# A change to a kernel

A Trainium2 kernel in Tile. Each change is traced through the code before it is run; then its result is given, and at the end why.

## The kernel

This version passes the check below.

~~~python
import math
from contextlib import ExitStack
import concourse.bass as bass
import concourse.tile as tile
from concourse import mybir
from concourse.bass import ds
from concourse.masks import make_identity
from concourse._compat import with_exitstack
F32 = mybir.dt.float32
I32 = mybir.dt.int32
I16 = mybir.dt.int16
BF16 = mybir.dt.bfloat16
U8 = mybir.dt.uint8
AF = mybir.ActivationFunctionType
OP = mybir.AluOpType
AX = mybir.AxisListType
ENG = mybir.EngineType
PSUM = bass.MemoryType.PSUM
P = 128
S = 64
V = 32
V3 = 3 * V
D = S + V3
TB = 5
BG = 25
EG = BG * TB * P
BT = 3
EB = BT * P
W = 16
Q = 4
KB = 4
SIDE = KB * BT
CT = 2 * SIDE
AHEAD = 3 * CT
NF = 4
OWN = 68
BATCH = 16
EVERY = 2
MARGIN = 128
NO = 16
NWT = 224
NPR = 2 * S + 3 * V3
ROWS = 4 * W
CYC = [(i, (i + 1) % 3, (i + 2) % 3) for i in range(3)]
PIECE = {k: n for n, k in enumerate(
    ("w2a", "w2b", "D0", "D1", "D2", "C0", "C1", "C2", "w1a", "w1b", "B0", "B1", "B2"))}
@with_exitstack
def gnn_kernel(
    ctx: ExitStack,
    tc: tile.TileContext,
    x,
    xs_t,
    xv_t,
    attr,
    src,
    dst,
    dst_b,
    ea,
    es_t,
    lin1_ws,
    lin1_wv,
    fc_w1,
    fc_w2,
    sc_ws,
    sc_wv,
    lin2_ws,
    lin2_wv,
    out,
):
    nc = tc.nc
    N = x.shape[0]
    NT = attr.shape[1]
    NP = NT * P
    G = src.shape[0]
    GT = src.shape[2]
    TT = G * GT
    NB = -(-TT // BT)
    RATE = round(N / NB)
    assert NP >= N - 1 + W
    consts = ctx.enter_context(tc.tile_pool(name="consts", bufs=1))
    dram = ctx.enter_context(tc.tile_pool(name="dram", bufs=1, space=bass.MemoryType.DRAM))
    h_tab = dram.tile([N, D], F32, name="h_tab")
    bounds = dram.tile([1, NB], I32, name="bounds")
    of_tile = dram.tile([1, NB * BT], I32, name="of_tile")
    least = dram.tile([1, 1], I32, name="least")
    in_order = ctx.enter_context(ExitStack())
    in_order.enter_context(tc.manual_schedule(
        engines={ENG.PE, ENG.DVE, ENG.Activation, ENG.Pool, ENG.SP}))
    rel = consts.tile([P, TT], I16, name="rel")
    rows = consts.tile([1, NB], I32, name="rows")
    early = consts.tile([1, 1], F32, name="early")
    zero = consts.tile([P, 1], F32, name="zero")
    nc.vector.memset(zero, 0.0)
    ones = consts.tile([1, P], F32, name="ones")
    nc.vector.memset(ones, 1.0)
    again = consts.tile([1, 1], I32, name="again")
    redo = consts.tile([1, 1], I32, name="redo")
    loads = ctx.enter_context(tc.tile_pool(name="loads", bufs=2))
    ends = ctx.enter_context(ExitStack())
    ends_pool = ends.enter_context(tc.tile_pool(name="ends", bufs=1))
    def quads(halves):
        out = []
        for t in range(0, max(halves), 2):
            out.append([(half, u) for u in range(t, t + 2) for half in range(2) if u < halves[half]])
        return out
    chunks = [(c, (SIDE, SIDE)) for c in range(0, TT - CT + 1, CT)]
    left = len(chunks) * CT
    if left < TT:
        assert BT <= TT - left < 2 * BT
        chunks.append((left, (BT, TT - left - BT)))
    def tile_of(c, half, u):
        t0, halves = chunks[c]
        return t0 + half * halves[0] + u
    steps = []
    for c, (_, halves) in enumerate(chunks):
        for i, slots in enumerate(quads(halves)):
            steps.append((c, i, [(tile_of(c, half, u), half, u) for half, u in slots]))
    slot_of = {}
    for _, _, tiles in steps:
        for t, _, _ in tiles:
            slot_of[t] = len(slot_of)
    aheads = {}
    def ahead(t):
        a0 = t // AHEAD * AHEAD
        if a0 not in aheads:
            n = min(AHEAD, TT - a0)
            idx = loads.tile([P, AHEAD], I32, name="idx")
            eat = loads.tile([P, AHEAD, 4], F32, name="eat")
            k = 0
            while k < n:
                g, u = divmod(a0 + k, GT)
                m = min(n - k, GT - u)
                nc.sync.dma_start(idx[:, k:k + m], src[g][:, u:u + m])
                nc.sync.dma_start(eat[:, k:k + m].rearrange("p t k -> p (t k)"),
                                  ea[g].rearrange("p t k -> p (t k)")[:, 4 * u:4 * (u + m)])
                k += m
            aheads[a0] = a0, idx, eat
        return aheads[a0]
    def index(t):
        a0, idx, _ = ahead(t)
        return idx[:, t - a0:t - a0 + 1]
    def by_slots(out, of, n, f):
        m = n // CT
        for u in range(SIDE if m else 0):
            o, i = out[:, 2 * u:2 * u + 1], of[:, u:u + 1]
            f(bass.AP(tensor=o.tensor, offset=o.offset,
                      ap=[o.ap[0], [CT * o.ap[1][0], m], [o.ap[1][0], 2], *o.ap[2:]]),
              bass.AP(tensor=i.tensor, offset=i.offset,
                      ap=[i.ap[0], [CT * i.ap[1][0], m], [SIDE * i.ap[1][0], 2], *i.ap[2:]]),
              u // BT, m)
        return m * CT
    def blocks_of(j):
        c, k = divmod(j, KB)
        n = -(-chunks[c][1][0] // BT)
        return 2 * KB * c + k, 2 * KB * c + n + k
    def in_pairs(a):
        return a.rearrange("o (c k h) -> o h c k", k=KB, h=2)
    ess = {}
    def load_chunk(c, queue=nc.sync):
        if c in ess:
            return
        t0, halves = chunks[c]
        es = ess[c] = loads.tile([2 * S, SIDE * P], F32, name="es")
        for half, n in enumerate(halves):
            to = es[half * S:(half + 1) * S]
            e0 = (t0 + half * halves[0]) * P
            queue.dma_start(to[:, :n * P], es_t[:, e0:e0 + n * P])
    ident = consts.tile([P, P], F32, name="ident")
    make_identity(nc, ident)
    iota_i = consts.tile([P, W], I32, name="iota_i")
    nc.gpsimd.iota(iota_i, pattern=[[1, W]], base=0, channel_multiplier=0)
    eps = consts.tile([P, 1], F32, name="eps")
    nc.vector.memset(eps, 1e-5)
    w1 = consts.tile([2 * S, 2 * S], F32, name="w1")
    nc.vector.memset(w1, 0.0)
    w2 = consts.tile([2 * S, 2, NWT], F32, name="w2")
    nc.vector.memset(w2, 0.0)
    l2 = consts.tile([P, 11, V3], F32, name="l2")
    nc.vector.memset(l2, 0.0)
    share = ends_pool.tile([1, NB], I32, name="share")
    even = NB // (2 * KB) * 2 * KB
    U = 4
    dt = ends_pool.tile([P, TT], I32, name="dt")
    base_f = ends_pool.tile([1, NB], F32, name="base_f")
    assert N % 4 == 0
    QN = N // 4
    CH = U * P
    starts = list(range(0, QN, CH))
    with tc.tile_pool(name="nodes", bufs=len(starts)) as nodes, tc.tile_pool(
        name="nodes_ps", bufs=6, space=PSUM
    ) as nps, tc.tile_pool(name="z_ps", bufs=2, space=PSUM) as zps:
        loaded = []
        def load(c0):
            cn = min(CH, QN - c0)
            xw = nodes.tile([P, 2, 2, CH], F32, name="xw")
            xz = nodes.tile([P, CH], F32, name="xz")
            for k, m in enumerate((xs_t, xv_t)):
                nc.sync.dma_start(xw[:, k, :, :cn],
                                  bass.AP(tensor=m.tensor, offset=m[0:1, c0:c0 + 1].offset,
                                          ap=[[2 * QN, P], [QN, 2], [1, cn]]))
            z = xv_t[2 * V:2 * V + 1, c0:c0 + 1]
            nc.sync.dma_start(xz[:, :cn], bass.AP(tensor=z.tensor, offset=z.offset,
                                                  ap=[[QN, P], [1, cn]]))
            loaded.append((c0, cn, xw, xz))
        load(starts[0])
        def spread(w, ap):
            return bass.AP(tensor=w.tensor, offset=w.offset, ap=[*ap, [1, w.shape[1]]])
        ws = ends_pool.tile([P, S], F32, name="ws")
        nc.scalar.dma_start(ws, spread(lin1_ws, [[S, S], [0, 2]]))
        wv = ends_pool.tile([P, V], F32, name="wv")
        for i in range(2):
            nc.scalar.dma_start(wv[i * S:(i + 1) * S], spread(lin1_wv, [[V, V], [0, 2]]))
        wz = ends_pool.tile([P, V], F32, name="wz")
        nc.scalar.dma_start(wz, spread(lin1_wv, [[V, V], [0, 4]]))
        NQ = -(-QN // P)
        at_q = ends_pool.tile([P, 4, NQ], F32, name="at_q")
        for q in range(4):
            t0, s = divmod(q * QN, P)
            nc.gpsimd.dma_start(at_q[:P - s, q], attr[s:, t0:t0 + NQ])
            if s:
                m = min(NQ, NT - t0 - 1)
                assert m == NQ or P - s >= QN - (NQ - 1) * P
                nc.gpsimd.dma_start(at_q[P - s:, q, :m], attr[:s, t0 + 1:t0 + 1 + m])
        nc.gpsimd.iota(share[:, :even], pattern=[[2 * KB * RATE, even // (2 * KB)], [RATE, KB], [KB * RATE, 2]],
                       base=0, channel_multiplier=0)
        nc.gpsimd.iota(share[:, even:], pattern=[[RATE, NB - even]], base=even * RATE, channel_multiplier=0)
        for c0 in starts[1:3]:
            load(c0)
        nc.scalar.dma_start(dt[0:1], dst[0:1])
        at = consts.tile([P, NT], F32, name="at")
        nc.scalar.dma_start(at, attr)
        for c0 in starts[3:]:
            load(c0)
        l1s = consts.tile([P, 2, S], F32, name="l1s")
        l1v = consts.tile([P, 2, 2, V], F32, name="l1v")
        l1z = consts.tile([P, 4, V], F32, name="l1z")
        halves = ends_pool.tile([P, 2], F32, name="halves")
        sides = ends_pool.tile([P, 2, 2], F32, name="sides")
        quarter = ends_pool.tile([P, 4], F32, name="quarter")
        nc.vector.tensor_reduce(halves, ident.rearrange("p (r h) -> p h r", h=2), AX.X, OP.add)
        nc.vector.tensor_scalar_mul(halves, halves, 1.0 / math.sqrt(S))
        nc.vector.tensor_mul(l1s, ws[:, None, :].to_broadcast([P, 2, S]),
                             halves[:, :, None].to_broadcast([P, 2, S]))
        nc.vector.tensor_reduce(sides, ident.rearrange("p (i r h) -> p h i r", i=2, h=2), AX.X, OP.add)
        nc.vector.tensor_scalar_mul(sides, sides, 1.0 / math.sqrt(V))
        nc.vector.tensor_mul(l1v, wv[:, None, None, :].to_broadcast([P, 2, 2, V]),
                             sides[:, :, :, None].to_broadcast([P, 2, 2, V]))
        nc.vector.tensor_reduce(quarter, ident.rearrange("p (c q) -> p q c", q=4), AX.X, OP.add)
        nc.vector.tensor_scalar_mul(quarter, quarter, 1.0 / math.sqrt(V))
        nc.vector.tensor_mul(l1z, wz[:, None, :].to_broadcast([P, 4, V]),
                             quarter[:, :, None].to_broadcast([P, 4, V]))
        scales = []
        def scale(most):
            for m, by in scales[:most]:
                nc.vector.tensor_scalar_mul(m, m, by)
            del scales[:most]
        def block_diagonal(name, w, n, scale, queue=nc.scalar):
            k = w.shape[0]
            m = consts.tile([n * k, n * k], F32, name=name)
            nc.vector.memset(m, 0.0)
            for i in range(n):
                queue.dma_start(m[i * k:(i + 1) * k, i * k:(i + 1) * k], w)
            if scale != 1.0:
                scales.append((m, scale))
            return m
        index(0)
        raw = ends_pool.tile([2 * S, NWT], F32, name="raw")
        for half in range(2):
            r = slice(half * S, (half + 1) * S)
            nc.sync.dma_start(w1[r, r], fc_w1)
            nc.sync.dma_start(raw[r], fc_w2)
        def bases():
            firsts = dt[0:1, 0:(even - 1) * BT + 1:BT].rearrange("o (c h k) -> o h c k", k=KB, h=2)
            for half in range(2):
                nc.vector.tensor_copy(in_pairs(rows[:, :even])[:, half], firsts[:, half])
            nc.vector.tensor_copy(rows[:, even:], dt[0:1, even * BT:(NB - 1) * BT + 1:BT])
            nc.vector.tensor_copy(base_f, rows)
            nc.vector.tensor_sub(share, rows, share)
            nc.vector.tensor_reduce(early, share, AX.X, OP.min)
            nc.vector.tensor_scalar(early, early, -float(MARGIN), None, op0=OP.is_lt)
        for c0, cn, xw, xz in loaded:
            if c0 == 3 * CH:
                bases()
            ht = nodes.tile([P, 4, U, D], F32, name="ht", bufs=3)
            pz = zps.tile([P, U, 4, V], F32, name="pz")
            b0 = c0 // P
            nb = -(-cn // P)
            for u in range(nb):
                c = slice(u * P, min(cn, (u + 1) * P))
                n = c.stop - c.start
                ps = nps.tile([P, 2, 2, 2, S], F32, name="hp")
                for s in range(2):
                    for k, m in enumerate((l1s.rearrange("p h c -> p (h c)"),
                                           l1v.rearrange("p h i c -> p (h i c)"))):
                        nc.tensor.matmul(ps[:n, :, s, k], xw[:, k, s, c], m, start=True, stop=True)
                nc.vector.tensor_mul(
                    ht[:n, :, u, :P], ps[:n].rearrange("p h s k c -> p (h s) (k c)"),
                    at_q[:n, :, b0 + u, None].to_broadcast([n, 4, P]))
                nc.tensor.matmul(pz[:n, u].rearrange("p q c -> p (q c)"), xz[:, c],
                                 l1z.rearrange("p q c -> p (q c)"), start=True, stop=True)
            n = min(cn, P)
            assert cn == nb * P or nb == 1
            nc.vector.tensor_mul(
                ht[:n, :, :nb, P:], pz[:n, :nb].rearrange("p u q c -> p q u c"),
                at_q[:n, :, b0:b0 + nb, None].to_broadcast([n, 4, nb, V]))
            for q in range(4):
                r0 = q * QN + c0
                (nc.sync if cn < CH else nc.gpsimd).dma_start(
                    h_tab[r0:r0 + cn, :].rearrange("(u p) d -> p u d", p=n), ht[:n, q, :nb])
    lo_ps = ends.enter_context(tc.tile_pool(name="lo_ps", bufs=1, space=PSUM))
    lo = lo_ps.tile([P, -(-NB // 512) * 512], F32, name="lo")
    for b0 in range(0, NB, 512):
        b1 = min(NB, b0 + 512)
        nc.tensor.matmul(lo[:, b0:b1], ones, base_f[:, b0:b1], start=True, stop=True)
    load_chunk(0, nc.gpsimd)
    nc.gpsimd.dma_start(dt, dst)
    half_at = consts.tile([P, NT], F32, name="half_at")
    nc.vector.tensor_scalar_mul(half_at, at, 0.5)
    iota = consts.tile([P, W], F32, name="iota")
    nc.vector.tensor_copy(iota, iota_i)
    for half in range(2):
        r = slice(half * S, (half + 1) * S)
        at_c = 0
        for a, b in ((64, 128), (0, 64), (192, 224), (160, 192), (128, 160)):
            nc.vector.tensor_scalar_mul(w2[r, half, at_c:at_c + b - a], raw[r, a:b], 1.0 / math.sqrt(64))
            at_c += b - a
    scs = consts.tile([S, V3], F32, name="scs")
    nc.sync.dma_start(scs, sc_ws)
    scv = block_diagonal("scv", sc_wv, 3, 1.0 / math.sqrt(V), nc.sync)
    al_s = 0.25 / math.sqrt(96)
    al_v = 0.25 / math.sqrt(128)
    maps = [("s", 0, ("w1a", "w1b"), lin2_ws, 0, 0, al_s)]
    maps += [("v", 0, (f"B{i}",), lin2_wv, S, i * V, al_v) for i in range(3)]
    for i, j, l in CYC:
        maps += [("s", 1 + i, (f"C{i}",), lin2_ws, S, 0, al_s / math.sqrt(3)),
                 ("v", 1 + i, ("w2a", "w2b"), lin2_wv, 0, i * V, al_v),
                 ("v", 1 + i, (f"D{j}",), lin2_wv, S + V, l * V, -al_v / math.sqrt(2)),
                 ("v", 1 + i, (f"D{l}",), lin2_wv, S + V, j * V, al_v / math.sqrt(2))]
    terms = {}
    for to, part, pieces, w, r0, c0, by in maps:
        for k, piece in enumerate(pieces):
            four, at_p = divmod(PIECE[piece], 4)
            if four == 3:
                at_p = 3 - (len(PIECE) - 1) % 4 + at_p
            m = terms.setdefault((to, part, four), len(terms))
            at_r = at_p * V
            r = l2[at_r:at_r + V, m, c0:c0 + w.shape[1]]
            nc.sync.dma_start(r, w[r0 + k * V:r0 + (k + 1) * V])
            scales.append((r, by))
    assert len(terms) == 11
    scales.append((scs, 1.0 / math.sqrt(S)))
    def relative(out, of, b0, m):
        l = lo[:, 2 * b0:2 * b0 + 1]
        nc.vector.tensor_tensor(
            out, of, bass.AP(tensor=l.tensor, offset=l.offset,
                             ap=[l.ap[0], [2 * KB * l.ap[1][0], m], [l.ap[1][0], 2]]), op=OP.subtract)
    for t in range(by_slots(rel, dt, TT, relative), TT):
        nc.vector.tensor_tensor(rel[:, slot_of[t]:slot_of[t] + 1], dt[:, t:t + 1],
                                lo[:, t // BT:t // BT + 1], op=OP.subtract)
    ends.close()
    sums = ctx.enter_context(tc.tile_pool(name="sums", bufs=1))
    acc = sums.tile([V3, 2, NP], F32, name="acc")
    ZP = 16
    assert NP % ZP == 0
    def clear(k):
        c = slice(k * (NP // ZP), (k + 1) * (NP // ZP))
        nc.scalar.copy(acc[:, :, c], zero[:V3, :, None].to_broadcast([V3, 2, NP // ZP]))
    class Banks:
        def __init__(self, pool, name, cols, bufs):
            self.tiles = [pool.tile([P, cols], F32, name=f"{name}{k}") for k in range(bufs)]
            self.next = 0
        def tile(self, shape, dtype, name, tag=None):
            t = self.tiles[self.next]
            self.next = (self.next + 1) % len(self.tiles)
            flat = t[:shape[0], :math.prod(shape[1:])]
            names = "abc"[:len(shape) - 1]
            return flat.rearrange(f"p ({' '.join(names)}) -> p {' '.join(names)}",
                                  **dict(zip(names[1:], shape[2:])))
    def hidden(pool, psum, es, halves, t0, n):
        ph = psum.tile([2 * S, Q * P], F32, name="ph", tag="misc")
        hid = pool.tile([2 * S, Q * P], F32, name="hid")
        ends = [max(0, min(n, m - t0)) for m in halves]
        assert ends[0] >= ends[1]
        for k, c0, c1 in ((2 * S, 0, ends[1]), (S, ends[1], ends[0])):
            if c1 > c0:
                c = slice(c0 * P, c1 * P)
                nc.tensor.matmul(ph[:k, c], w1[:k, :k], es[:k, t0 * P + c0 * P:t0 * P + c1 * P],
                                 start=True, stop=True)
                nc.scalar.activation(hid[:k, c], ph[:k, c], AF.Silu, scale=1.0 / math.sqrt(64))
        return hid
    def gather(pool, idx):
        hg = pool.tile([P, Q, D], F32, name="hg")
        for t, i in enumerate(idx):
            nc.gpsimd.indirect_dma_start(
                out=hg[:, t, :], out_offset=None, in_=h_tab,
                in_offset=bass.IndirectOffsetOnAxis(ap=i, axis=0))
        return hg
    own = [n for n in range(OWN + 8, len(steps) - 4, OWN) if len(steps[n][2]) == Q]
    by_bytes = h_tab.rearrange("n d -> (n d)").bitcast(U8)
    row_bytes = 4 * D
    def places(pool, n):
        at_bytes = pool.tile([Q, P], I32, name="at_bytes")
        for k, (t, _, _) in enumerate(steps[n][2]):
            g, u = divmod(t, GT)
            with nc.allow_non_contiguous_dma(reason="the indices of one tile"):
                nc.sync.dma_start(at_bytes[k:k + 1], src[g][:, u:u + 1].rearrange("p u -> u p"))
        return at_bytes
    def rows_of(pool, at_bytes):
        hq = pool.tile([P, Q, D], F32, name="hq", bufs=1)
        flat_hq = hq.rearrange("p t d -> p (t d)").bitcast(U8)
        def job(t, p0):
            _, values = nc.values_load_multi_w_load_instructions(
                at_bytes[t:t + 1, p0:p0 + BATCH], engines=[ENG.SP], min_val=0,
                max_val=(N - 1) * row_bytes,
                skip_runtime_bounds_check_because="every entry of src is the index of a node")
            for p, v in enumerate(values, p0):
                nc.sync.dma_start(flat_hq[p:p + 1, t * row_bytes:(t + 1) * row_bytes],
                                  by_bytes[ds(v, row_bytes)][None])
        return hq, [lambda t=t, p0=p0: job(t, p0) for t in range(Q) for p0 in range(0, P, BATCH)]
    def weights(psum, hid, slots):
        pw = psum.tile([P, Q, 256], F32, name="pw")
        n = len(slots)
        for t in range(0, n, 2):
            half, c = slots[t]
            m = min(2, n - t)
            assert half == 0 and all(slots[t + k] == (k, c) for k in range(m))
            nc.tensor.matmul(pw[:, t:t + m, :NWT], hid[:m * S, c * P:(c + 1) * P], w2[:m * S, :m],
                             start=True, stop=True)
        return pw
    def products(pool, pw, hg, n, between=None):
        pr = pool.tile([P, Q, NPR], F32, name="pr", bufs=3)
        full = pr[:, :n, PIECE["w2a"] * V:]
        two = bass.AP(tensor=full.tensor, offset=full.offset,
                      ap=[full.ap[0], full.ap[1], [(PIECE["w1a"] - PIECE["w2a"]) * V, 2], [1, S]])
        nc.vector.tensor_mul(
            two,
            pw[:, :n, :2 * S].rearrange("p t (k c) -> p t k c", k=2),
            hg[:, :n, None, :S].to_broadcast([P, n, 2, S]))
        if between:
            between.pop(0)()
        for k, first in enumerate(("D0", "C0", "B0")):
            first = PIECE[first] * V
            nc.vector.tensor_mul(
                pr[:, :n, first:first + V3].rearrange("p t (i c) -> p t i c", i=3),
                pw[:, :n, None, 2 * S + k * V:2 * S + (k + 1) * V].to_broadcast([P, n, 3, V]),
                hg[:, :n, S:].rearrange("p t (i c) -> p t i c", i=3))
            if between:
                between.pop(0)()
        return pr
    def select(pool, r, e):
        oh = pool.tile([P, W], F32, name="oh")
        nc.vector.tensor_tensor(oh, r.to_broadcast([P, W]), iota, op=OP.is_equal)
        sel = pool.tile([P, 1, 4, W], F32, name="sel1")
        nc.vector.tensor_mul(sel, oh[:, None, None, :].to_broadcast([P, 1, 4, W]),
                             e[:, None, :, None].to_broadcast([P, 1, 4, W]))
        return sel
    sorted_eat = {}
    def by_slot(t):
        a0, _, eat = ahead(t)
        if a0 not in sorted_eat:
            n = min(AHEAD, TT - a0)
            eas = loads.tile([P, AHEAD, 4], F32, name="eas")
            m = n // CT
            for u in range(0, SIDE if m else 0, 2):
                o, i = eas[:, 2 * u:2 * u + 1], eat[:, u:u + 1]
                nc.scalar.copy(
                    bass.AP(tensor=o.tensor, offset=o.offset,
                            ap=[o.ap[0], [4 * CT, m], [8, 2], [4, 2], [1, 4]]),
                    bass.AP(tensor=i.tensor, offset=i.offset,
                            ap=[i.ap[0], [4 * CT, m], [4, 2], [4 * SIDE, 2], [1, 4]]))
            m *= CT
            for k in range(m, n):
                o = slot_of[a0 + k] - a0
                nc.scalar.copy(eas[:, o], eat[:, k])
            sorted_eat[a0] = eas
        return sorted_eat[a0]
    def one_hot(tiles, pw):
        n = len(tiles)
        t0 = slot_of[tiles[0][0]]
        oh = pw[:, :n, NWT:NWT + W]
        nc.vector.tensor_tensor(oh, rel[:, t0:t0 + n, None].to_broadcast([P, n, W]),
                                iota[:, None, :].to_broadcast([P, n, W]), op=OP.is_equal)
        return oh
    def select_quad(pool, tiles, oh):
        n = len(tiles)
        u = slot_of[tiles[0][0]] % AHEAD
        sel = pool.tile([P, Q, 4, W], F32, name="sel", bufs=3)
        nc.vector.tensor_mul(
            sel[:, :n], oh[:, :, None, :].to_broadcast([P, n, 4, W]),
            by_slot(tiles[0][0])[:, u:u + n, :, None].to_broadcast([P, n, 4, W]))
        return sel
    def add_tile(pa, half, sel, t, pr, start, stop):
        nc.tensor.matmul(pa[half * ROWS:(half + 1) * ROWS, :NPR],
                         sel[:, t].rearrange("p k w -> p (k w)"), pr, start=start, stop=stop)
    def turned(psum, sa, tt, b, n):
        pt = psum.tile([P, 512], F32, name="pt", tag="misc")
        k = n * ROWS
        for four in range(4):
            c = min(four * P, NPR - P)
            nc.tensor.transpose(pt[:, four * P:four * P + k], sa[:k, c:c + P], ident[:k, :k])
        by = pt.rearrange("c (f b k n) -> c f k b n", f=4, b=2, k=4)
        nc.scalar.copy(tt[:, :6, b:b + n].rearrange("c (f k) b n -> c f k b n", f=2),
                       by[:, :2, 1:, :n])
        nc.scalar.copy(tt[:, 6:, b:b + n], by[:, 2:, 0, :n])
    def second(pool, psum, tt, nb):
        po = psum.tile([V3, 2, NO, W], F32, name="po", tag="misc")
        for k, to in enumerate("sv"):
            of = [key for key in terms if key[0] == to]
            for n, (_, part, four) in enumerate(of):
                assert part and four < 2 or not part and four >= 2
                r = slice(P - V if four == 3 else 0, P)
                a = tt[r, four * 3 + part - 1 if part else 4 + four]
                nc.tensor.matmul(po[:, k, :nb], l2[r, terms[to, part, four]], a[:, :nb],
                                 start=(n == 0), stop=(n == len(of) - 1))
        os = pool.tile([V3, 2, NO, W], F32, name="os", bufs=1)
        nc.scalar.copy(os[:, :, :nb], po[:, :, :nb])
        return os
    def add(base, os, b):
        window = acc[:, :, ds(base, W)]
        nc.vector.tensor_add(window, window, os[:, :, b])
    def finish(fin, psum, t0, nt, p, most=NF):
        whole = nt if p == P else nt - 1
        xt = fin.tile([P, most, D], F32, name="xt", bufs=2)
        held = []
        if whole < nt:
            nc.vector.memset(xt[:, whole], 0.0)
        parts = [(slice(t0 * P, (t0 + whole) * P), slice(0, whole), P)] if whole else []
        if whole < nt:
            parts.append((slice((t0 + whole) * P, (t0 + whole) * P + p), slice(whole, nt), p))
        for nodes_of, k, n in parts:
            nc.sync.dma_start(xt[:n, k], x[nodes_of, :].rearrange("(t p) d -> p t d", p=n))
        def turn(k):
            if not held:
                held.extend(fin.tile([P, most, *shape], F32, name=name) for name, shape in (
                    ("g", [V3]), ("y", [D]), ("st", [6]), ("mv", [2]), ("rs", [])))
            g, y = held[:2]
            c = (t0 + k) * P
            pp = psum.tile([P, 512], F32, name="pp", tag="misc")
            for m in range(2):
                nc.tensor.transpose(pp[:, m * V3:(m + 1) * V3], acc[:, m, c:c + P], ident[:V3, :V3])
            half = half_at[:, t0 + k:t0 + k + 1]
            nc.scalar.activation(g[:, k], pp[:, :V3], AF.Tanh, scale=half)
            pg = pp[:, 2 * V3:2 * V3 + D]
            def gate():
                nc.vector.scalar_tensor_tensor(pg[:, :S], g[:, k, :S], 1.0, pp[:, :S],
                                               op0=OP.add, op1=OP.mult)
                nc.vector.scalar_tensor_tensor(
                    pg[:, S:].rearrange("p (c i) -> p i c", i=3),
                    g[:, k, None, S:].to_broadcast([P, 3, V]), 1.0,
                    pp[:, V3:2 * V3].rearrange("p (i c) -> p i c", i=3),
                    op0=OP.add, op1=OP.mult)
                nc.vector.scalar_tensor_tensor(y[:, k], pg, half, xt[:, k],
                                               op0=OP.mult, op1=OP.add)
            return gate
        def moments():
            _, y, st, mv, _ = held
            for k in range(nt):
                nc.vector.bn_stats(st[:, k], y[:, k])
            for k in range(nt):
                nc.vector.bn_aggr(mv[:, k], st[:, k])
        def root():
            mv, rs = held[3:]
            nc.scalar.activation(rs[:, :nt], mv[:, :nt, 1], AF.Sqrt, bias=eps)
        def norm():
            _, y, _, mv, rs = held
            nc.vector.reciprocal(rs[:, :nt], rs[:, :nt])
            for k in range(nt):
                nc.vector.tensor_scalar(y[:, k], y[:, k], mv[:, k, 0:1], rs[:, k:k + 1],
                                        op0=OP.subtract, op1=OP.mult)
            for nodes_of, k, n in parts:
                nc.sync.dma_start(out[nodes_of, :].rearrange("(t p) d -> p t d", p=n), y[:n, k])
        return [lambda k=k: turn(k) for k in range(nt)] + [
            moments, root, norm]
    tiles_of_nodes = -(-N // P)
    LAST = NF
    jobs = [(t, min(NF, tiles_of_nodes - LAST - t), P)
            for t in range(0, tiles_of_nodes - LAST, NF)]
    last_job = (tiles_of_nodes - LAST, LAST, N - (tiles_of_nodes - 1) * P)
    with tc.tile_pool(
        name="fin", bufs=1
    ) as fin, tc.tile_pool(
        name="mine", bufs=2
    ) as mine, tc.tile_pool(
        name="late", bufs=2
    ) as late, tc.tile_pool(name="edge", bufs=2) as edge, tc.tile_pool(
        name="deep", bufs=4
    ) as deep, tc.tile_pool(name="banks", bufs=1, space=PSUM) as banks:
        pw_ps = Banks(banks, "pw", Q * 256, 2)
        pa_ps = Banks(banks, "pa", 512, 2)
        misc_ps = Banks(banks, "misc", 512, 2)
        hids = {}
        def farthest(pool):
            far = pool.tile([P, 2], F32, name="far", bufs=1)
            def of(k, op):
                nc.vector.tensor_reduce(far[:, k:k + 1], rel, AX.X, op)
            def both():
                nc.vector.tensor_scalar(far[:, 0:1], far[:, 0:1], -float(W - 1), None, op0=OP.add)
                nc.vector.tensor_scalar(far[:, 1:2], far[:, 1:2], -1.0, None, op0=OP.mult)
                nc.vector.tensor_tensor(far[:, 0:1], far[:, 0:1], far[:, 1:2], op=OP.max)
                pf = misc_ps.tile([1, P], F32, name="pf", tag="misc")
                nc.tensor.transpose(pf, far[:, 0:1], ident)
                out = pool.tile([1, 1], F32, name="out_of", bufs=1)
                nc.vector.tensor_reduce(out, pf, AX.X, OP.max)
                nc.vector.tensor_scalar(again, out, 0.0, float(G), op0=OP.is_gt, op1=OP.mult)
                nc.vector.tensor_scalar(out, out, 0.0, None, op0=OP.is_gt)
                nc.vector.tensor_tensor(redo, early, out, op=OP.max)
            return {20: lambda: of(0, OP.max), 22: lambda: of(1, OP.min), 24: both}
        def fetch(n):
            if n < len(steps):
                c, i, tiles = steps[n]
                if i == 0:
                    load_chunk(c)
                for t, _, _ in tiles:
                    ahead(t)
        at_of, hq_of, rows_due = {}, {}, []
        def fetch_rows(n):
            for m in own:
                if n == max(1, m - OWN - 6):
                    at_of[m] = places(mine, m)
                if n == m - OWN + 2:
                    nc.vector.tensor_scalar_mul(at_of[m], at_of[m], float(row_bytes))
                    hq_of[m], jobs = rows_of(mine, at_of[m])
                    rows_due.extend((m, job) for job in jobs)
            if n % EVERY == 0 and rows_due:
                rows_due.pop(0)[1]()
            assert all(m > n for m, _ in rows_due)
        def hide(n):
            if n >= len(steps):
                return
            c, i, _ = steps[n]
            if i % 2:
                return
            load_chunk(c)
            hids[c, i // 2] = hidden(edge, misc_ps, ess[c], chunks[c][1], 2 * i, 4)
        CHN = 500
        def self_connection(c0):
            cn = min(CHN, N - c0)
            xs = loads.tile([S, CHN], F32, name="xs2", bufs=1)
            nc.sync.dma_start(xs[:, :cn], xs_t[:, c0:c0 + cn])
            xv = loads.tile([V3, CHN], F32, name="xv2", bufs=1)
            nc.sync.dma_start(xv[:, :cn], xv_t[:, c0:c0 + cn])
            def part(k, w, t):
                p = misc_ps.tile([V3, CHN], F32, name="psc", tag="misc")
                nc.tensor.matmul(p[:, :cn], w, t[:, :cn], start=True, stop=True)
                return lambda: nc.vector.tensor_add(acc[:, k, c0:c0 + cn], acc[:, k, c0:c0 + cn],
                                                    p[:, :cn])
            return [lambda: part(0, scs, xs), lambda: part(1, scv, xv)]
        pas = {}
        tts = {}
        turns = []
        maps_due, turns_due, adds = [], [], []
        def due(queue, n):
            out = []
            while queue and queue[0][0] <= n:
                out.append(queue.pop(0)[1:])
            return out
        def close(j, n):
            sa = late.tile([P, NPR], F32, name="sa")
            nc.scalar.copy(sa, pas.pop(j)[:, :NPR])
            turns_due.append((n + 2, j, sa))
        def turn_blocks(n, j, sa):
            if not turns:
                tts[0] = late.tile([P, 8, NO, W], F32, name="tt", bufs=1)
            turned(misc_ps, sa, tts[0], len(turns), 2)
            turns.extend((2 * j, 2 * j + 1))
            if len(turns) == NO or NB - 2 * j - 2 in (28, 18, 8, 0):
                done = list(turns)
                turns.clear()
                maps_due.append((n + 1, done))
        def output(n, blocks):
            while adds:
                for a in add_up(adds[0][0]):
                    add(*a)
            os = second(late, misc_ps, tts[0], len(blocks))
            at_base = {}
            run = sorted(blocks)
            while run:
                m = 1
                while m < len(run) and run[m] == run[0] + m:
                    m += 1
                _, values = nc.values_load_multi_w_load_instructions(
                    rows[0:1, run[0]:run[0] + m], engines=[ENG.DVE], min_val=0, max_val=N - 1,
                    skip_runtime_bounds_check_because="every entry of dst is the index of a node")
                at_base.update(zip(run[:m], values))
                run = run[m:]
            adds.extend((n + 2, b, os, k, at_base[b]) for k, b in enumerate(blocks))
        assert NB % 2 == 0
        ended = set()
        def sum_up(n, tiles, pr, sel):
            for slot, (t, half, u) in sorted(enumerate(tiles), key=lambda k: (k[1][2], k[1][1])):
                k, m = divmod(u, BT)
                j = t // CT * KB + k
                b = blocks_of(j)[half]
                assert b == t // BT
                if j not in pas and m == 0:
                    pas[j] = pa_ps.tile([P, 512], F32, name="pa")
                stop = m == BT - 1 or t == TT - 1
                add_tile(pas[j], half, sel, slot, pr[:, slot], start=(m == 0), stop=stop)
                if stop:
                    ended.add(b)
                    if set(blocks_of(j)) <= ended:
                        close(j, n)
        def add_up(n):
            if not adds or adds[0][0] > n:
                return []
            _, b, os, k, base = adds.pop(0)
            waiting.discard(blocks_of(b // 2)[b % 2])
            return [(base, os, k)]
        waiting = set(range(NB))
        to_do = list(jobs)
        turning, doing = [], []
        def begin():
            if to_do and not turning and not doing:
                t, nt, p = to_do[0]
                end = (t + nt - 1) * P + p
                if not waiting or min(waiting) * RATE >= end + MARGIN:
                    job = finish(fin, misc_ps, *to_do.pop(0))
                    turning.extend(job[:nt])
                    doing.extend(job[nt:])
        with in_order:
            fetch(0)
            hide(0)
            waits = []
            pieces = list(range(0, N, CHN))
            products_due = []
            checks = farthest(late)
            for n, (c, i, tiles) in enumerate(steps):
                if 2 <= n < 2 + ZP // 2:
                    for k in range(2):
                        clear(2 * (n - 2) + k)
                if 1 <= n < 10:
                    scale(3)
                if n in checks:
                    checks[n]()
                fetch(n + 4)
                fetch_rows(n)
                hg = hq_of.pop(n) if n in own else gather(deep, [index(t) for t, _, _ in tiles])
                pw = weights(pw_ps, hids[c, i // 2], [(half, u - i // 2 * 4) for _, half, u in tiles])
                rest = turning.pop(0)() if turning else None
                step_on = not rest and doing.pop(0) if doing and not turning and not rest else None
                ready = []
                def first(n=n):
                    if rest:
                        rest()
                    ready.extend(add_up(n))
                oh = one_hot(tiles, pw)
                pr = products(edge, pw, hg, len(tiles), [first, lambda n=n: ready.extend(add_up(n))])
                sel = select_quad(edge, tiles, oh)
                for a in ready:
                    add(*a)
                if step_on:
                    step_on()
                begin()
                waits.append((tiles, pr, sel))
                while len(waits) > (2 if n + 4 < len(steps) else 1):
                    sum_up(n, *waits.pop(0))
                hide(n + 2)
                if n + 2 != len(steps):
                    for blocks, in due(maps_due, n):
                        output(n, blocks)
                    for j, sa in due(turns_due, n):
                        turn_blocks(n, j, sa)
                if products_due:
                    products_due.pop(0)()()
                if n % 30 == 13 and pieces:
                    products_due.extend([lambda: (lambda: None)] * 3 + self_connection(pieces.pop(0)))
            assert not pieces and not products_due and not scales
            nc.gpsimd.drain()
            last_steps = finish(fin, misc_ps, *last_job, most=LAST)
            n = len(steps)
            while waits:
                sum_up(n, *waits.pop(0))
            while turns_due or maps_due:
                n += 1
                for blocks, in due(maps_due, n):
                    output(n, blocks)
                for j, sa in due(turns_due, n):
                    turn_blocks(n, j, sa)
            assert len(adds) <= NO
            n += 2
            while adds:
                for a in add_up(n) + add_up(n):
                    add(*a)
            while turning or doing or to_do:
                begin()
                for f in turning:
                    f()()
                for f in doing:
                    f()
                turning.clear()
                doing.clear()
            for f in last_steps[:LAST]:
                f()()
            for f in last_steps[LAST:]:
                f()
        n_redo = nc.values_load(redo[0:1, 0:1], min_val=0, max_val=1)
        with tc.For_i(0, n_redo, 1):
            n_again = nc.values_load(again[0:1, 0:1], min_val=0, max_val=G)
            for half in range(2):
                nc.sync.dma_start(
                    bounds[:, :even].rearrange("o (c h k) -> o h c k", k=KB, h=2)[:, half],
                    in_pairs(rows[:, :even])[:, half])
            nc.sync.dma_start(bounds[:, even:], rows[:, even:])
            for t in range(BT):
                nc.sync.dma_start(of_tile[0].rearrange("(b t) -> b t", t=BT)[:, t:t + 1],
                                  bounds[0, :, None])
            with tc.For_i(0, n_again, 1) as g, tc.For_i(0, GT, 1) as k:
                t = g * GT + k
                idx = loads.tile([P, 1], I32, name="idx1", bufs=1)
                nc.sync.dma_start(idx, src[ds(g, 1), :, ds(k, 1)].rearrange("o p t -> p (o t)"))
                eat = loads.tile([P, 4], F32, name="eat1", bufs=1)
                nc.sync.dma_start(eat, ea[ds(g, 1), :, ds(k, 1)].rearrange("o p t k -> p (o t k)"))
                base0 = loads.tile([P, 1], I32, name="base1", bufs=1)
                nc.sync.dma_start(base0, of_tile[0:1, ds(t, 1)].to_broadcast([P, 1]))
                to = loads.tile([P, 1], I32, name="to1", bufs=1)
                nc.sync.dma_start(to, dst[:, ds(t, 1)])
                line = loads.tile([1, P], I32, name="line1", bufs=1)
                with nc.allow_non_contiguous_dma(reason="one tile's destinations"):
                    nc.sync.dma_start(line, dst[:, ds(t, 1)].rearrange("p o -> o p"))
                ends = loads.tile([1, 2], I32, name="ends1", bufs=1)
                for k, op in enumerate((OP.min, OP.max)):
                    nc.vector.tensor_reduce(ends[:, k:k + 1], line, AX.X, op)
                nc.sync.dma_start(least, ends[:, 0:1])
                low = loads.tile([P, 1], I32, name="low1", bufs=1)
                nc.sync.dma_start(low, least.to_broadcast([P, 1]))
                es = loads.tile([2 * S, SIDE * P], F32, name="es")
                nc.sync.dma_start(es[:S, :P], es_t[:, ds(t * P, P)])
                hid = hidden(edge, misc_ps, es, (1, 0), 0, 1)
                hg = gather(deep, [idx])
                pr = products(edge, weights(pw_ps, hid, [(0, 0)]), hg, 1)
                r = edge.tile([P, 1], F32, name="r", bufs=1)
                had = edge.tile([P, 2], F32, name="had", bufs=1)
                nc.vector.tensor_tensor(r, to, base0, op=OP.subtract)
                nc.vector.tensor_scalar(had[:, 0:1], r, 0.0, None, op0=OP.is_ge)
                nc.vector.tensor_scalar(had[:, 1:2], r, float(W), float(2 * NP), op0=OP.is_lt,
                                        op1=OP.mult)
                nc.vector.tensor_mul(had[:, 0:1], had[:, 0:1], had[:, 1:2])
                nc.vector.tensor_tensor(r, to, low, op=OP.subtract)
                nc.vector.tensor_add(r, r, had[:, 0:1])
                first = nc.values_load(ends[0:1, 0:1], min_val=0, max_val=N - 1)
                last = nc.values_load(ends[0:1, 1:2], min_val=0, max_val=N - 1)
                with tc.For_i(first, last + 1, W) as base:
                    base = nc.s_assert_within(
                        base, 0, N - 1, skip_runtime_bounds_check_because="it is at most `last`")
                    pa = pa_ps.tile([P, 512], F32, name="pa")
                    sel = select(late, r, eat)
                    add_tile(pa, 0, sel, 0, pr[:, 0], start=True, stop=True)
                    sa = late.tile([P, NPR], F32, name="sa")
                    nc.scalar.copy(sa[:ROWS], pa[:ROWS, :NPR])
                    tt = late.tile([P, 8, NO, W], F32, name="tt", bufs=1)
                    turned(misc_ps, sa, tt, 0, 1)
                    add(base, second(late, misc_ps, tt, 1), 0)
                    nc.vector.tensor_scalar_add(r, r, -float(W))
            for pool, job, most in [(fin, job, NF) for job in jobs] + [(fin, last_job, LAST)]:
                job_steps = finish(pool, misc_ps, *job, most=most)
                for f in job_steps[:job[1]]:
                    f()()
                for f in job_steps[job[1]:]:
                    f()
_WEIGHTS = ["lin1_ws", "lin1_wv", "fc_w1", "fc_w2", "sc_ws", "sc_wv", "lin2_ws", "lin2_wv"]
def kernel(**inputs):
    import numpy as _np
    import concourse.bacc as _bacc
    import concourse.tile as _tile
    from concourse import mybir as _mybir
    from concourse.bass_utils import run_bass_kernel_spmd as _run
    def given(name):
        return _np.asarray(inputs[name])
    x, src, dst = given("x"), given("src"), given("dst")
    n, e = x.shape[0], src.shape[0]
    nt = -(-(n - 1 + W) // P)
    attr = _np.zeros(nt * P, x.dtype)
    attr[:n] = given("node_vec1")[:, 0]
    tiles = BG * TB
    laid = {
        "x": x,
        "xs_t": x[:, :S].T,
        "xv_t": x[:, S:].reshape(n, V, 3).transpose(2, 1, 0).reshape(V3, n),
        "attr": attr.reshape(nt, P).T,
        "src": src.reshape(-1, tiles, P).transpose(0, 2, 1),
        "dst": dst.reshape(-1, P).T,
        "dst_b": dst.reshape(-1, EG),
        "ea": given("edge_attr_4").reshape(-1, tiles, P, 4).transpose(0, 2, 1, 3),
        "es_t": given("edge_attr_64").T,
        **{k: given(f"L0_gnn_{k}") for k in _WEIGHTS},
    }
    nc = _bacc.Bacc("TRN2", target_bir_lowering=False, num_devices=1)
    arrays, args = {}, []
    for name, a in laid.items():
        a = _np.ascontiguousarray(a)
        arrays[f"in_{name}_dram"] = a
        args.append(nc.dram_tensor(f"in_{name}_dram", a.shape, _mybir.dt.from_np(a.dtype),
                                   kind="ExternalInput").ap())
    args.append(nc.dram_tensor("out_0_dram", x.shape, F32, kind="ExternalOutput").ap())
    with _tile.TileContext(nc) as tc:
        gnn_kernel(tc, *args)
    r = _run(nc, [arrays], core_ids=[0])
    return r.results[0]["out_0_dram"]
~~~

## The check

Each version is built for the chip and then run in the instruction-level simulator with its race detector on. The run must end, and the outputs must be finite and agree with the reference within bounds. A version can fail by a data race, a semaphore race, a deadlock, NaN or inf, wrong values, a read of memory that it has not written, or a refusal by the build. The simulator fills memory that was never written with NaN and refuses most reads of bytes that still belong to an earlier tile. Tile gives a tile its slot at its first write; tiles of one tag take their slots in the order in which the code first writes them, while other ready work may be reordered; a deadlock over slots is found when the kernel is built. The race detector takes semaphore waits and drains, with what follows from them, as order. Queue order serves between TensorE's matmuls and transposes, except in the row-tile case below; on another engine it does not order a compute instruction's write after an earlier compute instruction's read, whatever the distance. It also counts as data races, when nothing orders them, two engines on one PSUM bank and 32-partition quadrant, reads included; two matmuls from different row tiles of one tiling mode into one bank and quadrant; and two Pool instructions in which different Q7 cores both read or both write the same 16 partitions, the cores being counted from each operand's start partition. A wait on an engine's compute instruction covers its earlier compute instructions. Most reads of SBUF or PSUM bytes last written under another tensor's name are refused, padding included.

## Change 1, to the kernel above

~~~diff
--- before.py
+++ after.py
@@ -186,6 +186,7 @@
     QN = N // 4
     CH = U * P
     starts = list(range(0, QN, CH))
+    starts = starts[-1:] + starts[:-1]
     with tc.tile_pool(name="nodes", bufs=len(starts)) as nodes, tc.tile_pool(
         name="nodes_ps", bufs=6, space=PSUM
     ) as nps, tc.tile_pool(name="z_ps", bufs=2, space=PSUM) as zps:
@@ -213,14 +214,14 @@
         wz = ends_pool.tile([P, V], F32, name="wz")
         nc.scalar.dma_start(wz, spread(lin1_wv, [[V, V], [0, 4]]))
         NQ = -(-QN // P)
-        at_q = ends_pool.tile([P, 4, NQ], F32, name="at_q")
+        at_k = ends_pool.tile([P, 4, NQ], F32, name="at_k")
         for q in range(4):
             t0, s = divmod(q * QN, P)
-            nc.gpsimd.dma_start(at_q[:P - s, q], attr[s:, t0:t0 + NQ])
+            nc.gpsimd.dma_start(at_k[:P - s, q], attr[s:, t0:t0 + NQ])
             if s:
                 m = min(NQ, NT - t0 - 1)
                 assert m == NQ or P - s >= QN - (NQ - 1) * P
-                nc.gpsimd.dma_start(at_q[P - s:, q, :m], attr[:s, t0 + 1:t0 + 1 + m])
+                nc.gpsimd.dma_start(at_k[P - s:, q, :m], attr[:s, t0 + 1:t0 + 1 + m])
         nc.gpsimd.iota(share[:, :even], pattern=[[2 * KB * RATE, even // (2 * KB)], [RATE, KB], [KB * RATE, 2]],
                        base=0, channel_multiplier=0)
         nc.gpsimd.iota(share[:, even:], pattern=[[RATE, NB - even]], base=even * RATE, channel_multiplier=0)
@@ -231,6 +232,7 @@
         nc.scalar.dma_start(at, attr)
         for c0 in starts[3:]:
             load(c0)
+        at_q = at_k.rearrange("p q b -> p b q")
         l1s = consts.tile([P, 2, S], F32, name="l1s")
         l1v = consts.tile([P, 2, 2, V], F32, name="l1v")
         l1z = consts.tile([P, 4, V], F32, name="l1z")
@@ -281,32 +283,34 @@
         for c0, cn, xw, xz in loaded:
             if c0 == 3 * CH:
                 bases()
-            ht = nodes.tile([P, 4, U, D], F32, name="ht", bufs=3)
+            ht = nodes.tile([P, U, 4, D], F32, name="ht", bufs=3)
             pz = zps.tile([P, U, 4, V], F32, name="pz")
             b0 = c0 // P
             nb = -(-cn // P)
-            for u in range(nb):
-                c = slice(u * P, min(cn, (u + 1) * P))
-                n = c.stop - c.start
+            blocks = [slice(u * P, min(cn, (u + 1) * P)) for u in range(nb)]
+            n = min(cn, P)
+            assert all(c.stop - c.start == n for c in blocks)
+            for u, c in enumerate(blocks):
+                nc.tensor.matmul(pz[:n, u].rearrange("p q c -> p (q c)"), xz[:, c],
+                                 l1z.rearrange("p q c -> p (q c)"), start=True, stop=True)
+            nc.vector.tensor_mul(
+                ht[:n, :nb, :, P:], pz[:n, :nb],
+                at_q[:n, b0:b0 + nb, :, None].to_broadcast([n, nb, 4, V]))
+            for u, c in enumerate(blocks):
                 ps = nps.tile([P, 2, 2, 2, S], F32, name="hp")
                 for s in range(2):
                     for k, m in enumerate((l1s.rearrange("p h c -> p (h c)"),
                                            l1v.rearrange("p h i c -> p (h i c)"))):
                         nc.tensor.matmul(ps[:n, :, s, k], xw[:, k, s, c], m, start=True, stop=True)
                 nc.vector.tensor_mul(
-                    ht[:n, :, u, :P], ps[:n].rearrange("p h s k c -> p (h s) (k c)"),
-                    at_q[:n, :, b0 + u, None].to_broadcast([n, 4, P]))
-                nc.tensor.matmul(pz[:n, u].rearrange("p q c -> p (q c)"), xz[:, c],
-                                 l1z.rearrange("p q c -> p (q c)"), start=True, stop=True)
-            n = min(cn, P)
-            assert cn == nb * P or nb == 1
-            nc.vector.tensor_mul(
-                ht[:n, :, :nb, P:], pz[:n, :nb].rearrange("p u q c -> p q u c"),
-                at_q[:n, :, b0:b0 + nb, None].to_broadcast([n, 4, nb, V]))
-            for q in range(4):
-                r0 = q * QN + c0
-                (nc.sync if cn < CH else nc.gpsimd).dma_start(
-                    h_tab[r0:r0 + cn, :].rearrange("(u p) d -> p u d", p=n), ht[:n, q, :nb])
+                    ht[:n, u, :, :P], ps[:n].rearrange("p h s k c -> p (h s) (k c)"),
+                    at_q[:n, b0 + u, :, None].to_broadcast([n, 4, P]))
+                to = h_tab.rearrange("(q r) d -> r q d", q=4)[c0 + u * P:c0 + u * P + n]
+                if n == P:
+                    nc.gpsimd.dma_start(to, ht[:, u])
+                else:
+                    for q in range(4):
+                        nc.gpsimd.dma_start(to[:, q], ht[:n, u, q])
     lo_ps = ends.enter_context(tc.tile_pool(name="lo_ps", bufs=1, space=PSUM))
     lo = lo_ps.tile([P, -(-NB // 512) * 512], F32, name="lo")
     for b0 in range(0, NB, 512):
~~~

### Trace

1. Hunks in order.
 - `starts = starts[-1:] + starts[:-1]`: rotates the node chunks, so the last, possibly short, chunk is loaded and processed first. Touches the order of tags `xw`, `xz`, `ht`, `pz`, `hp`.
 - `at_q` becomes the tile `at_k`, same shape `[P, 4, NQ]`, with both DMA destinations renamed.
 - `at_q = at_k.rearrange("p q b -> p b q")`: a view, no instruction.
 - Loop body: `ht` becomes `[P, U, 4, D]`. The `pz` matmuls and their multiply move ahead of the `hp` matmuls. The multiplies use new index order. Stores become one per 128-row block over all four quarters, on gpsimd. The short block becomes four gpsimd stores in place of sync stores.

2. Rotation. N is not printed. The old `assert cn == nb * P or nb == 1` restricts the last chunk, and the program passes it. A worked example that fits is N = 12500: QN = 3125, CH = 512, `starts` = 0, 512, ..., 3072, and the last `cn` is 53. After rotation it is [3072, 0, 512, ..., 2560], seven entries. `load(starts[0])`, `starts[1:3]` and `starts[3:]` still cover each entry once. The pool has `bufs=len(starts)`, seven slots for seven `xw`, so no load waits for a slot.

3. Does the first, short load read out of bounds or leave bytes unwritten that are read? `load(3072)` writes `xw[:, k, :, :53]` and `xz[:, :53]`. The only block is slice(0, 53), so the matmuls read `xw[:, k, s, 0:53]` and `xz[:, 0:53]`. The last source element is at 127*6250 + 3125 + 3072 + 52 = 799999, the last of 64*12500. Every byte read was written.

4. Is `bases()` still called once, with its inputs present? The test is `c0 == 3 * CH`, by value and not position. It fires at 1536, now the fifth trip of the example. If 1536 were itself the last start, it would fire on the first trip. Its inputs are `dt[0:1]`, from the scalar DMA, and `share`, from the gpsimd iotas, both coded before the loop. Either position is served, since Tile makes the waits.

5. `at_k`. Writers are the same DMAs under the new name, and the view refers to that same tile, so reads through `at_q` are reads of `at_k`'s bytes. Nothing is left naming an old tile `at_q`. In the example NQ = 25 and NT = 98. For q = 3, `t0, s` = 73, 31, and m = 24, so `at_k[97:, 3, 24]` stays unwritten. Is it read now? Block 24 is used only with n = 53, through `at_q[:n, b0:b0 + nb, :, None]`, partitions 0 to 52. The column is safe, and `assert m == NQ or P - s >= QN - (NQ - 1) * P` guards the general case.

6. The `pz` part. `pz` is `[128, 4, 4, 32]` fp32, 2048 bytes, exactly one bank. `nodes_ps` holds six banks and `z_ps` two, eight in all, as before. Each matmul writes 128 columns of `pz[:n, u]` with start=True. Does a later start harm an earlier block in the bank? The Trainium skill's PSUM page says such a start clears bits, not data, over the bank. No block is accumulated further, so the data stand. The vector multiply is coded after all nb of them, and no later matmul of this tile follows it, so PE and DVE do not meet in this bank. The tile two trips later takes the slot only after that multiply is done.

7. Shapes of the first multiply: out `ht[:n, :nb, :, P:]` is [n, nb, 4, 32], since D - P = 32. `pz[:n, :nb]` is [n, nb, 4, 32]. The scalar operand is [n, nb, 4, 1] broadcast to [n, nb, 4, V], with steps 1, NQ, 0. Three free dims, the same number as the replaced instruction. One input lies in PSUM and the other in SBUF, all starting at partition 0, legal for VectorE. For trip one it is [53, 1, 4, 32], with `b0` = 24.

8. Second multiply: out `ht[:n, u, :, :P]` is [n, 4, 128]. `ps` rearranged is (h s), (k c) = 4, 128. The factor is `at_q[:n, b0 + u, :, None]`, [n, 4, 1]. The quarter index is h*2+s on the `ps` side. The load places partition pairs, two quarters per half-row, so h*2+s is quarter q, the order already used. The `pz` side has q directly. Both land in `ht[p, u, q]`, columns 0–127 and 128–159, disjoint and together all 160. No column stored is left unwritten.

9. Stores. `h_tab.rearrange("(q r) d -> r q d", q=4)` gives row r of quarter q at node q*QN + r. The slice starts at c0 + u*128 and has n rows, so partition p, quarter q goes to node q*QN + c0 + u*128 + p. The old form gave q*QN + c0 + u*n + p, with n = 128, or u = 0 for a single short block. They agree. Middle trip c0 = 1024, u = 2: rows 1280 to 1407 in each quarter. Last trip c0 = 2560, u = 3: rows 2944 to 3071. The short chunk fills 3072 to 3124. All of 0 to 3124 is covered once.

10. Operand legality of the store. The SBUF side is `ht[:, u]`, [128, 4, 160], partitions from dim 0 only. The DRAM side has steps 160, QN*160, 1, a contiguous last dim of 640 bytes. Run count per store is 128*4 = 512, equal to the old 128 partitions by 4 blocks, so descriptor load per DMA does not rise. The source is fp32 and so is the destination. For the short block, `to[:, q]` and `ht[:n, u, q]` are both [53, 160].

11. Is a store of block u ordered after both writers? It reads columns written by the first multiply and by block u's multiply; both are coded ahead of it, and Tile tracks the overlap. The next blocks' multiplies write `ht[:, u+1]`, other bytes, so the in-flight DMA is not disturbed. `ht` has three slots: the fourth `ht`'s first write is the `pz` multiply, and it must await the four stores of the first. Those stores wait on earlier DVE instructions, in gpsimd program order behind the `at_k` loads and iotas. No cycle forms. PE's six `hp` slots are freed by multiplies coded earlier as well.

12. Do readers of `h_tab` now miss a write? The gathers name the whole `h_tab`, and `rows_of` reads it through `by_bytes` at register offsets on sync. All stores are now on gpsimd, where the skill's DMA page says that queue position does not order a dependent DMA, only the completion semaphore. So the tracked dependency matters. Could the strided view hide a store from the tracker? The view is of the same DRAM tile, and a whole-tensor read overlaps any extent. If the bounds of two interleaved stores are taken as overlapping, the result is an extra wait on an earlier store, not a loop.

13. Names. `blocks`, `to`, `n`, `c`, `u` are reassigned later before use; `blocks_of` is distinct. `ht` keeps 4*4*160 floats, so space does not grow. PSUM reuse by `lo_ps` waits on the releases of the closed pools, whose last readers are coded multiplies.

14. Weighing. Nothing found fails. The riskiest new access is the strided store through `to`, closed by `[c0 + u * P:c0 + u * P + n]` matching the old rows and by the whole-table read in `in_=h_tab`. A pass is forecast; the residue of doubt is the builder's treatment of the strided DRAM view.

Verdict before the run: it passes the check (chance of passing: 89 in 100).

### Result

The version passed the check. It also gave the right result on a Trainium2 chip.

## Why change 1 passed

A near version read memory that it had not written, or went out of bounds:

~~~text
RuntimeError: Attempt to read data for sbuf tensor at_k_121 (id: 28) accessed memory that's partially uninitialized
~~~

From that version to this one:

~~~diff
--- before.py
+++ after.py
@@ -215,5 +215,4 @@
         nc.scalar.dma_start(wz, spread(lin1_wv, [[V, V], [0, 4]]))
         NQ = -(-QN // P)
-        at_q = ends_pool.tile([P, NQ, 4], F32, name="at_q")
         at_k = ends_pool.tile([P, 4, NQ], F32, name="at_k")
         for q in range(4):
@@ -234,5 +233,5 @@
         for c0 in starts[3:]:
             load(c0)
-        nc.vector.tensor_copy(at_q, at_k.rearrange("p q b -> p b q"))
+        at_q = at_k.rearrange("p q b -> p b q")
         l1s = consts.tile([P, 2, S], F32, name="l1s")
         l1v = consts.tile([P, 2, 2, V], F32, name="l1v")
~~~

The easiest break was the table of node attributes, `at_k`. For the last quarter, `m = min(NQ, NT - t0 - 1)` can shorten the second DMA, `at_k[P - s:, q, :m]`. In the trace's example (N = 12500, not printed) NQ = 25 and m = 24, so `at_k[97:, 3, 24]` is never written. Those bytes are safe only while nobody reads them.

In the passing version `at_q = at_k.rearrange("p q b -> p b q")` issues no instruction. Every read is limited by `:n`. The short block, the only user of the last column, reads partitions 0 to 52, and `assert m == NQ or P - s >= QN - (NQ - 1) * P` guarantees those were written.

The near version instead issued `nc.vector.tensor_copy(at_q, at_k.rearrange("p q b -> p b q"))`, a read of the entire tile. The message names `at_k_121` as "partially uninitialized", which matches that copy. The deciding rule, that a read of unwritten memory fails, comes from the check and the message. The hole comes from the code.

The kernel before the change was protected in the same way: it had the same unwritten tail but read the tile only through `at_q[:n, ...]`.

The trace in hindsight. The forecast was right. Step 5 decided it: it found the unwritten tail of `at_k`, recounted NQ = 25, NT = 98 and m = 24, and closed it with the `:n` bound and the assert. Both versions have these lines; what separates them is the view in place of the full copy. The concrete sizes rest on a guessed N, though the assert carries the argument for any N. Step 12 left the builder's treatment of the strided `h_tab` view open; the simulator pass settles that these stores and the gathers are ordered there, and the chip run gave the right result.

To carry over. When a tile filled by clipped DMAs is re-laid out, check whether the new access reads the whole tile or only the written part: a view keeps each reader's bounds, while a full copy also reads the unwritten tail.
